# A change to a kernel

A Trainium2 kernel in Tile for eight cores. Each change is traced through the code before it is run; then its result is given, and at the end why.

## The inputs

From the reference program:

~~~python
kernel_name = 'mk_flamingo_gated_d1_seqx_r4_3d3011'
~~~

The reference program's inputs, by name, type and shape, before any split over the cores:

~~~text
x: bfloat16 [4, 512, 512]
ctx_1024: bfloat16 [4, 512, 256]
g_xattn: bfloat16 [1]
g_ffn: bfloat16 [1]
L0_xattn_in_proj_w: bfloat16 [512, 256]
L0_xattn_conv_w: bfloat16 [512, 4]
L0_xattn_conv_b: bfloat16 [512]
L0_xattn_x_proj_w: bfloat16 [48, 512]
L0_xattn_dt_proj_w: bfloat16 [512, 16]
L0_xattn_dt_proj_b: bfloat16 [512]
L0_xattn_A_log: bfloat16 [512, 16]
L0_xattn_D: bfloat16 [512]
L0_ffn_Wr: bfloat16 [32, 512]
L0_ffn_U: bfloat16 [32, 512, 16]
L0_ffn_V: bfloat16 [32, 16, 512]
L0_ffn_attr: bfloat16 [32, 32]
L0_ffn_Wa: bfloat16 [1, 32]
~~~

## The kernel

This version passes the check below.

~~~python
import functools
from types import SimpleNamespace
from concourse import bass, mybir
from concourse.libnrt import (
    TRN2_NUM_CORES_PER_NODE,
    PhysicalAddress,
    get_dma_mask_from_physical,
    logical_to_physical_core_id,
)
from concourse.masks import make_identity
from concourse.kernels.custom_comms.operand import DstId, remote_transfer
F32 = mybir.dt.float32
BF = mybir.dt.bfloat16
ALU = mybir.AluOpType
AF = mybir.ActivationFunctionType
NODE = TRN2_NUM_CORES_PER_NODE
L = 512
NCH = 3
OFF = (0, 256, 384)
WID = (256, 128, 128)
TBS = (128, 64, 64)
N = 16
NH = 4
def input_shard_spec():
    b = ("core_a", "core_b")
    return {
        "x": (b, None, None),
        "ctx_1024": (b, None, None),
        "L0_xattn_dt_proj_w": ("hbm", None),
        "L0_xattn_dt_proj_b": ("hbm",),
        "L0_xattn_A_log": ("hbm", None),
        "L0_xattn_D": ("hbm",),
    }
def _engines(mask, k):
    out, m = 0, 0
    for e in range(16):
        if mask >> e & 1 and m < k:
            out |= 1 << e
            m += 1
    assert m == k, (mask, k)
    return out
@functools.cache
def _plan(node_id_4):
    phys_of = [logical_to_physical_core_id(lg, node_id_4, trn_type="TRN2") for lg in range(NODE)]
    progs = {}
    for lg, ps in enumerate(phys_of):
        base = lg - lg % 8
        rank = lg % 8
        me, mate, root = ps, phys_of[base + (rank ^ 1)], phys_of[base]
        m_mate = get_dma_mask_from_physical(ps, mate)
        e_mate = _engines(m_mate, 8)
        e_self = _engines(get_dma_mask_from_physical(ps, ps) & ~e_mate, 8)
        e_root = _engines(get_dma_mask_from_physical(ps, root), 8)
        progs[ps] = (rank, (me, e_self), (mate, e_mate), (root, e_root))
    return tuple(progs[ph] for ph in range(NODE))
def kernel(tc, ins, outs):
    engines = {mybir.EngineType.PE, mybir.EngineType.Activation, mybir.EngineType.DVE,
               mybir.EngineType.Pool, mybir.EngineType.SP}
    with (
        tc.sbuf_pool(name="const", bufs=1) as cp,
        tc.sbuf_pool(name="work", bufs=6) as wp,
        tc.sbuf_pool(name="small", bufs=2) as sp,
        tc.psum_pool(name="psA", bufs=2) as psA,
        tc.psum_pool(name="psB", bufs=3) as psB,
        tc.psum_pool(name="psY", bufs=1) as psY,
        tc.manual_schedule(engines=engines),
    ):
        _emit(tc, ins, outs[0], cp, wp, sp, psA, psB, psY)
def _emit(tc, ins, out, cp, wp, sp, psA, psB, psY):
    nc = tc.nc
    V, S, G, T, SY = nc.vector, nc.scalar, nc.gpsimd, nc.tensor, nc.sync
    x, ctx = ins["x"], ins["ctx_1024"]
    P = "L0_xattn_"
    n_arms = NODE if _plan(0) == _plan(1) else 4 * NODE
    U32 = mybir.dt.uint32
    def cst(shape, dt, name):
        return cp.tile(shape, dt, name=name)
    def pa(shape, dt=F32):
        return psA.tile(shape, dt, name="pa")
    def pbt(shape, dt=F32):
        return psB.tile(shape, dt, name="pb")
    ctx_s = cst([128, 4, 256], BF, "ctx_s")
    w_s = cst([128, 4, 256], BF, "w_s")
    xp_s = cst([48, 512], BF, "xp_s")
    cw_s = cst([128, 4, 4], BF, "cw_s")
    cb_s = cst([128, 4], BF, "cb_s")
    dtw_s = cst([128, 2, 16], BF, "dtw_s")
    dtb_s = cst([128, 2], BF, "dtb_s")
    al_s = cst([128, 2, 16], BF, "al_s")
    D_s = cst([128, 2], BF, "D_s")
    gx_s = cst([128, 2], BF, "gx_s")
    xz_s = cst([128, 2, 512], BF, "xz_s")
    xr_s = cst([128, NCH, 512], BF, "xr_s")
    U_s = cst([128, 4, 512], BF, "U_s")
    V_s = cst([128, 4, 512], BF, "V_s")
    wr_s = cst([32, 512], BF, "wr_s")
    at_s = cst([32, 32], BF, "at_s")
    wa_s = cst([32, 1], BF, "wa_s")
    scr = nc.dram_tensor("c_rows", [N, L], BF)
    scrB = nc.dram_tensor("b_diag", [128, 4 * 64 * N], BF)
    S.dma_start(out=w_s[:], in_=ins[P + "in_proj_w"][:, :].rearrange("(t p) d -> p t d", p=128))
    SY.dma_start(out=ctx_s[:], in_=ctx[0].rearrange("(t p) d -> p t d", p=128))
    S.dma_start(out=cw_s[:], in_=ins[P + "conv_w"][:, :].rearrange("(t p) k -> p t k", p=128))
    SY.dma_start(out=xp_s[:], in_=ins[P + "x_proj_w"][:, :])
    SY.dma_start(out=dtw_s[:], in_=ins[P + "dt_proj_w"][:, :].rearrange("(t p) k -> p t k", p=128))
    SY.dma_start(out=cb_s[:], in_=ins[P + "conv_b"][:].rearrange("(t p) -> p t", p=128))
    SY.dma_start(out=dtb_s[:], in_=ins[P + "dt_proj_b"][:].rearrange("(t p) -> p t", p=128))
    SY.dma_start(out=al_s[:], in_=ins[P + "A_log"][:, :].rearrange("(t p) k -> p t k", p=128))
    SY.dma_start(out=D_s[:], in_=ins[P + "D"][:].rearrange("(t p) -> p t", p=128))
    warm = cst([128, 512], BF, "warm")
    V.memset(warm[:].bitcast(U32), 0)
    hs = SY.partition_id() % 2
    for t in range(2):
        SY.dma_start(out=xz_s[:, t, :], in_=x[0, bass.ds(hs * 256 + t * 128, 128), :])
    SY.dma_start(out=scrB[:, :].rearrange("p (a f) -> p a f", a=8), in_=warm[:].unsqueeze(1).broadcast_to([128, 8, 512]))
    SY.dma_start(out=wr_s[:], in_=ins["L0_ffn_Wr"][:, :])
    SY.dma_start(out=at_s[:], in_=ins["L0_ffn_attr"][:, :])
    SY.dma_start(out=wa_s[:], in_=ins["L0_ffn_Wa"][:, :].rearrange("o a -> a o"))
    for c in range(NCH):
        SY.dma_start(out=xr_s[:TBS[c], c, :], in_=x[0, bass.ds(hs * TBS[c] + OFF[c], TBS[c]), :])
    Uv = ins["L0_ffn_U"][:, :, :].rearrange("s (t p) r -> p t s r", p=128)
    def load_u(t):
        SY.dma_start(out=U_s[:, t, :].rearrange("p (s r) -> p s r", r=16), in_=Uv[:, t])
    for t in range(4):
        load_u(t)
    ident = cst([128, 128], BF, "ident")
    make_identity(nc, ident[:])
    G.dma_start(out=gx_s[:, 0:1], in_=ins["g_xattn"][:].unsqueeze(0).broadcast_to([128, 1]))
    G.dma_start(out=gx_s[:, 1:2], in_=ins["g_ffn"][:].unsqueeze(0).broadcast_to([128, 1]))
    S.preload_act_table_set("silu_and_others")
    pw = pbt([128, 512])
    for i in range(7):
        T.matmul(pw[:], warm[:, 0:128], warm[:], start=True, stop=True)
    idS = cst([128, 64], BF, "idS")
    G.tensor_tensor(idS[:], ident[:, 0:64], ident[:, 64:128], ALU.add)
    idN = cst([128, 64, NH], BF, "idN")
    G.tensor_copy(idN[:], idS[:].unsqueeze(2).broadcast_to([128, 64, NH]))
    mhalf = cst([128, 2], F32, "mhalf")
    V.memset(mhalf[:], -0.5)
    mone = cst([128, 1], F32, "mone")
    V.memset(mone[:], -1.0)
    eps = cst([128, 1], F32, "eps")
    V.memset(eps[:], 1e-5)
    ncmean = cst([128, 128], BF, "ncmean")
    V.memset(ncmean[:], -1.0 / 512)
    xin = cst([128, 4, 3 + L], BF, "xin")
    V.memset(xin[:, :, 0:3], 0.0)
    Wrc = cst([128, 4, 33], BF, "Wrc")
    V.memset(Wrc[:, :, 32:33], -1.0 / 512)
    big = cst([128, 2], F32, "big")
    V.memset(big[:], 1.0e30)
    hv = V.partition_id() % 2
    hg = G.partition_id() % 2
    Gt0 = cst([128, 8, 512], BF, "Gt0")
    Gt1 = cst([128, 4, 512], BF, "Gt1")
    Gt2 = cst([128, 4, 512], BF, "Gt2")
    Gt = [Gt0[:], Gt1[:], Gt2[:]]
    ctxT = cst([128, 2, 512], BF, "ctxT")
    wT = cst([128, 2, 512], BF, "wT")
    xpT = cst([128, 4, 48], BF, "xpT")
    dtT = cst([16, 2, 128], BF, "dtT")
    W2T = cst([128, 4, 256], BF, "W2T")
    cwf = cst([128, 4, 4], F32, "cwf")
    cbf = cst([128, 4], F32, "cbf")
    cdg = cst([128, 4, 4, 128], BF, "cdg")
    dtbf = cst([128, 2], F32, "dtbf")
    Df = cst([128, 2], F32, "Df")
    tg = cst([128, 2], F32, "tg")
    u = cst([128, 4, L], BF, "u")
    uo = cst([128, 2, L], BF, "uo")
    sz = cst([128, 2, L], BF, "sz")
    xd = cst([N, L], BF, "xd")
    BT = cst([128, 4, N], BF, "BT")
    dgB = cst([128, 4, 2, 64, 8], BF, "dgB")
    dgH = cst([128, 4, 64, NH], BF, "dgH")
    dgG = cst([128, 2, 64, NH], BF, "dgG")
    nA = cst([128, 2, N], F32, "nA")
    delta = cst([128, 2, L], F32, "delta")
    duP = cst([128, 2, 4, 256], BF, "duP")
    G.memset(duP[:].rearrange("p a b c -> p (a b c)").bitcast(U32), 0)
    duT = cst([128, 2, 2, 4, 128], BF, "duT")
    Cb = cst([128, N, L], BF, "Cb")
    mn = cst([128, 2, L], F32, "mn")
    Ddg = cst([128, 2, 128], BF, "Ddg")
    def tr_w(eh):
        q = pa([128, 2, 256], BF)
        for t in range(2):
            for d in range(2):
                T.transpose(q[:, d, t * 128:(t + 1) * 128], w_s[:, 2 * eh + t, d * 128:(d + 1) * 128], ident[:])
        V.tensor_copy(wT[:, :, eh * 256:(eh + 1) * 256], q[:])
    for d in range(2):
        q = pbt([128, 512], BF)
        for t in range(4):
            T.transpose(q[:, t * 128:(t + 1) * 128], ctx_s[:, t, d * 128:(d + 1) * 128], ident[:])
        S.copy(ctxT[:, d, :], q[:])
    tr_w(0)
    G.tensor_copy(cwf[:, 1:4], cw_s[:, 1:4])
    V.tensor_copy(cwf[:, 0:1], cw_s[:, 0:1])
    def mk_cdg(e):
        eng = V if e < 1 else G
        for k in range(4):
            eng.tensor_scalar(cdg[:, e, k, :], ident[:], cwf[:, e, k:k + 1], 1.0, ALU.mult, ALU.mult)
    def in_proj(e):
        q = pbt([128, 512])
        for d in range(2):
            T.matmul(q[:], wT[:, d, e * 128:(e + 1) * 128], ctxT[:, d, :], start=d == 0, stop=d == 1)
        if e == 0:
            S.copy(xin[:, e, 3:], q[:])
        else:
            V.tensor_copy(xin[:, e, 3:], q[:])
    def conv(e):
        q = pbt([128, 512])
        for k in range(4):
            T.matmul(q[:], cdg[:, e, k, :], xin[:, e, k:k + L], start=k == 0, stop=k == 3)
        S.activation(u[:, e, :], q[:], AF.Silu, bias=cbf[:, e:e + 1])
    mk_cdg(0)
    in_proj(0)
    tr_w(1)
    G.tensor_copy(cbf[:], cb_s[:])
    in_proj(1)
    mk_cdg(1)
    mk_cdg(2)
    mk_cdg(3)
    G.tensor_copy(dtbf[:], dtb_s[:])
    G.tensor_copy(Df[:], D_s[:])
    q = pa([128, 4, 48], BF)
    for e in range(4):
        T.transpose(q[:, e, :], xp_s[:, e * 128:(e + 1) * 128], ident[0:48, 0:48])
    S.copy(xpT[:], q[:])
    q = pa([16, 2, 128], BF)
    for e in range(2):
        T.transpose(q[:, e, :], dtw_s[:, e, :], ident[:])
    S.copy(dtT[:], q[:])
    st6 = cst([128, 2, 6], F32, "st6")
    mvz = cst([128, 2, 2], F32, "mvz")
    rz = cst([128, 2], F32, "rz")
    nmz = cst([128, 2], F32, "nmz")
    mrz = cst([128, 2], F32, "mrz")
    sg = cst([128, 2, L], BF, "sg")
    def z_stats(t):
        V.bn_stats(st6[:, t, :], xz_s[:, t, :])
        V.bn_aggr(mvz[:, t, :], st6[:, t, :])
    def z_rstd():
        V.tensor_scalar(rz[:], mvz[:, :, 1], 1e-5, None, ALU.add)
        G.tensor_tensor(rz[:], rz[:], mhalf[:], ALU.pow)
        G.tensor_tensor(mrz[:], mvz[:, :, 0], rz[:], ALU.mult)
        G.tensor_scalar(nmz[:], mrz[:], -1.0, 1.0, ALU.mult, ALU.mult)
    def z_silu(t):
        S.activation(sg[:, t, :], xz_s[:, t, :], AF.Silu, scale=rz[:, t:t + 1], bias=nmz[:, t:t + 1])
    def z_scale(t):
        G.tensor_scalar(sz[:, t, :], sg[:, t, :], tg[:, 0:1], 1.0, ALU.mult, ALU.mult)
    z_stats(0)
    z_stats(1)
    z_rstd()
    in_proj(2)
    conv(0)
    in_proj(3)
    for k in range(2):
        q = pa([128, 2, 256])
        for j in range(2):
            T.matmul(q[:, j, :], xp_s[0:16, (2 * k + j) * 128:(2 * k + j + 1) * 128],
                     dtT[:].rearrange("p a b -> p (a b)"), start=True, stop=True)
        V.tensor_copy(W2T[:, 2 * k:2 * k + 2], q[:])
    S.activation(tg[:], gx_s[:], AF.Tanh)
    z_silu(0)
    conv(1)
    for e in range(2):
        G.tensor_scalar(Ddg[:, e, :], ident[:], Df[:, e:e + 1], 1.0, ALU.mult, ALU.mult)
    conv(2)
    z_silu(1)
    conv(3)
    S.preload_act_table_set("natural_log_exp_and_others")
    pd = {}
    H = [slice(0, 256), slice(256, 512)]
    def dt_mm(e):
        pd[e] = pa([128, L])
        for k in range(3):
            T.matmul(pd[e][:], W2T[:, k, e * 128:(e + 1) * 128], u[:, k, :], start=k == 0, stop=False, skip_group_check=True)
    def dt_mm_last(e):
        for c in range(2):
            T.matmul(pd[e][:, H[c]], W2T[:, 3, e * 128:(e + 1) * 128], u[:, 3, H[c]], start=False, stop=True, skip_group_check=True)
    def sp_min(e, sl, eng=V):
        eng.tensor_scalar(mn[:, e, sl], pd[e][:, sl], dtbf[:, e:e + 1], 60.0, ALU.add, ALU.min)
    def sp_act(e, sl):
        S.activation(mn[:, e, sl], mn[:, e, sl], AF.Exp)
        S.activation(mn[:, e, sl], mn[:, e, sl], AF.Ln, bias=1.0)
    sixty = cst([128, 1], F32, "sixty")
    G.memset(sixty[:], 60.0)
    s_b = cst([128, 2], F32, "s_b")
    G.tensor_scalar(s_b[:], dtbf[:], -1.0, 60.0, ALU.mult, ALU.add)
    def sp_relu(e, sl):
        S.activation(mn[:, e, sl], pd[e][:, sl], AF.Relu, scale=-1.0, bias=s_b[:, e:e + 1])
    def sp_act2(e, sl):
        S.activation(mn[:, e, sl], mn[:, e, sl], AF.Exp, scale=-1.0, bias=sixty[:])
        S.activation(mn[:, e, sl], mn[:, e, sl], AF.Ln, bias=1.0)
    def sp_max(e, sl):
        V.scalar_tensor_tensor(delta[:, e, sl], pd[e][:, sl], dtbf[:, e:e + 1], mn[:, e, sl], ALU.add, ALU.max)
    def mk_du(e, c, eng, hr):
        blk = slice(0, 4) if c is None else slice(2 * c, 2 * c + 2)
        sl = slice(0, L) if c is None else H[c]
        eng.tensor_tensor(
            duP[:, e, blk].rearrange("p i (q k) -> p i q k", k=64)[:, :, 0:4:3, :],
            delta[:, e, sl].rearrange("p (i h k) -> p i h k", h=2, k=64),
            u[:, bass.ds(hr * 2 + e, 1), sl].rearrange("p o (i h k) -> p (o i) h k", h=2, k=64), ALU.mult)
    qT = {}
    def tr_duT(e, c, al=pbt):
        qT[(e, c)] = q = al([128, 2, 2, 128], BF)
        for i in range(2):
            for h in range(2):
                T.transpose(q[:, h, i, :], duP[:, e, 2 * c + i, h * 128:(h + 1) * 128], ident[:])
    def cp_duT(e, c, eng):
        eng(duT[:, e, :, 2 * c:2 * c + 2], qT.pop((e, c))[:])
    def mk_dgH(c):
        for lb in range(2 * c, 2 * c + 2):
            V.tensor_tensor(dgH[:, lb], idN[:], BT[:, lb, 0:NH].unsqueeze(1).broadcast_to([128, 64, NH]), ALU.mult)
    def mk_dgG():
        for lb in range(2):
            G.tensor_tensor(dgG[:, lb], idN[:], BT[:, lb, NH:2 * NH].unsqueeze(1).broadcast_to([128, 64, NH]), ALU.mult)
    def diag(lb, n0, n1):
        if n1 <= NH:
            return dgH[:, lb, :, n0:n1]
        if n1 <= 2 * NH and lb < 2:
            return dgG[:, lb, :, n0 - NH:n1 - NH]
        return dgB[:, lb, n0 // 8, :, n0 % 8:n0 % 8 + n1 - n0]
    dt_mm(0)
    dt_mm_last(0)
    q = pbt([128, 4, N])
    for lb in range(4):
        for e in range(4):
            T.matmul(q[:, lb, :], u[:, e, lb * 128:(lb + 1) * 128], xpT[:, e, 16:32], start=e == 0, stop=e == 3)
    px16 = pbt([N, L])
    for e in range(4):
        T.matmul(px16[:], xpT[:, e, 32:48], u[:, e, :], start=e == 0, stop=e == 3)
    dt_mm(1)
    dt_mm_last(1)
    sp_min(0, H[0])
    sp_act(0, H[0])
    sp_min(0, H[1])
    V.tensor_copy(BT[:], q[:])
    for hf in range(2):
        SY.dma_start(
            out=bass.AP(tensor=scrB, offset=hf * 64 * 4 * 64 * N, ap=[[4 * 64 * N + 8, 64], [512, 8], [1, 8]]),
            in_=BT[hf * 64:(hf + 1) * 64].rearrange("p b (h n) -> p (b h) n", h=2))
    mk_dgH(0)
    S.activation(nA[:], al_s[:], AF.Exp)
    G.tensor_scalar(nA[:], nA[:], -1.0, 1.0, ALU.mult, ALU.mult)
    S.copy(xd[:], px16[:])
    sp_act(0, H[1])
    SY.dma_start(out=scr[:, :], in_=xd[:])
    def ld_diag(lb0, lb1, h):
        SY.dma_start(
            out=dgB[:, lb0:lb1, h].rearrange("p b l n -> p b (l n)"),
            in_=scrB[:, :].rearrange("p (b h f) -> p b h f", b=4, h=2)[:, lb0:lb1, h])
    def ld_c(n0, n1, sl):
        SY.dma_start(out=Cb[:, n0:n1, sl], in_=scr[n0:n1, sl].unsqueeze(0).broadcast_to([128, n1 - n0, sl.stop - sl.start]))
    ld_c(0, 4, H[0])
    ld_diag(0, 2, 1)
    ld_diag(2, 3, 1)
    ld_c(4, 8, H[0])
    ld_c(8, 12, slice(0, 384))
    ld_c(12, N, slice(0, 384))
    ld_diag(3, 4, 1)
    ld_diag(2, 4, 0)
    ld_c(0, 8, H[1])
    ld_c(8, N, slice(384, L))
    sp_max(0, H[0])
    mk_du(0, 0, V, hv)
    mk_dgH(1)
    G.tensor_copy(uo[:], u[:, bass.ds(hg * 2, 2), :])
    mk_dgG()
    for t in range(2):
        z_scale(t)
    SY.dma_start(out=V_s[:], in_=ins["L0_ffn_V"][:, :, :].rearrange("s r h -> (s r) h").rearrange("(t p) h -> p t h", p=128))
    units = [(0, n, 2, 0, 256) for n in range(0, 8, 2)]
    units += [(0, n, 1, 0, 384) for n in range(8, N)]
    units += [(1, n, 2, 0, 256) for n in range(0, N, 2)]
    units += [(0, n, 4, 256, 384) for n in range(0, 8, 4)]
    units += [(1, n, 4, 256, 384) for n in range(0, N, 4)]
    units += [(e, n, 4, 384, 512) for e in range(2) for n in range(0, N, 4)]
    NU = len(units)
    pbs, dAs, hcs = {}, {}, {}
    a0 = cst([128, 2, 2, N], F32, "a0")
    a0h = cst([128, 2, 2, N], BF, "a0h")
    hA = [cst([128, 8 + 8 * e, 256], BF, f"hA{e}") for e in range(2)]
    hD = cst([128, 8, 384], BF, "hD")
    dC = cst([128, 8, 128], F32, "dC")
    fresh = set()
    hC = [[cdg[:].rearrange("p a b c -> p (a b) c"), xin[:].rearrange("p a b -> p (a b)")[:, 0:N * 128].rearrange("p (a b) -> p a b", a=N)],
          [cst([128, N, 128], BF, f"hC1{k}")[:] for k in range(2)]]
    dH = [cst([128, 2, 8, 128], F32, "dH0"), cst([128, 2, N, 128], F32, "dH1")]
    def hid(e, n0, n1, lo):
        if lo > 256 or (lo and (e or n0 < 8)):
            return hC[e][OFF.index(lo) - 1][:, n0:n1, :]
        if e == 0 and n0 >= 8:
            return hD[:, n0 - 8:n1 - 8, :]
        return hA[e][:, n0:n1, :]
    dn = cst([128, 2, 2, N], F32, "dn")
    def carry_dn(e):
        V.tensor_tensor(dn[:, e], nA[:, e, :].unsqueeze(1).broadcast_to([128, 2, N]),
                        delta[:, e, OFF[1]:L:128].unsqueeze(2).broadcast_to([128, 2, N]), ALU.mult)
    def carry_a(e):
        S.activation(a0[:, e], dn[:, e], AF.Exp)
    def carry(e, k, n0, n1):
        lo = 0 if k == 0 or (e == 0 and n0 >= 8) else OFF[1]
        V.tensor_tensor(a0h[:, e, k, n0:n1], a0[:, e, k, n0:n1], hid(e, n0, n1, lo)[:, :, OFF[k + 1] - 1 - lo], ALU.mult)
    def cut_at(e, *cols):
        st = cols[1] - cols[0] if len(cols) > 1 else 1
        S.copy(delta[:, e, cols[0]:cols[-1] + 1:st], big[:, 0:len(cols)])
        fresh.update((e, col) for col in cols)
    def b_mm(i):
        e, n, cnt, lo, hi = units[i]
        w = hi - lo
        pbs[i] = q = pbt([128, 512])
        qv = q[:, 0:cnt * w].rearrange("p (j l) -> p j l", j=cnt)
        for lb in range(lo // 128, hi // 128):
            for h in range(2):
                o = lb * 128 - lo + h * 64
                if cnt == 1:
                    T.matmul(q[:, o:o + 64], duT[:, e, h, lb, :], diag(lb, n, n + 1).rearrange("p l n -> p (l n)"), start=True, stop=True)
                else:
                    T.matmul(qv[:, :, o:o + 64], duT[:, e, h, lb, :], diag(lb, n, n + cnt).rearrange("p l n -> p n l"),
                             start=True, stop=lo == 0, skip_group_check=True)
        if lo:
            T.matmul(qv[:, :, 0], ident[:], a0h[:, e, OFF.index(lo) - 1, n:n + cnt], start=False, stop=True, skip_group_check=True)
    def exps(i):
        e, n, cnt, lo, hi = units[i]
        if lo:
            return
        if cnt == 1:
            dAs[i] = d = wp.tile([128, 512], F32, name="dA", bufs=5)
            S.activation(d[:, 0:hi], delta[:, e, 0:hi], AF.Exp, scale=nA[:, e, n:n + 1])
        else:
            dAs[i] = d = wp.tile([128, 512], F32, name="dA", bufs=5)
            assert e == 0 or (1, 0) in fresh
            for j in range(2):
                S.activation(d[:, H[j]], delta[:, e, H[0]], AF.Exp, scale=nA[:, e, n + j:n + j + 1])
    def exps_hi(e, n):
        assert (e, 384) in fresh and (e == 0 or (e, 256) in fresh)
        S.activation(dH[e][:, :, n, :], delta[:, e, H[1]].rearrange("p (c l) -> p c l", c=2), AF.Exp, scale=nA[:, e, n:n + 1])
    def exps_c2(n):
        assert (0, 384) in fresh
        S.activation(dC[:, n - 8, :], delta[:, 0, OFF[2]:L], AF.Exp, scale=nA[:, 0, n:n + 1])
    def zero0(n):
        V.memset(dH[0][:, 0, n:n + 4, 0], 0.0)
        if n:
            fresh.add((0, 256))
    def scan(i):
        e, n, cnt, lo, hi = units[i]
        q = pbs.pop(i)
        w = hi - lo
        h = hid(e, n, n + cnt, lo).rearrange("p j l -> p (j l)")
        if lo == 0:
            d = dAs.pop(i)[:, 0:cnt * w]
        elif e == 0 and n >= 8:
            d = dC[:, n - 8:n - 4, :].rearrange("p j l -> p (j l)")
        else:
            assert (e, lo) in fresh or i == 20
            d = dH[e][:, OFF.index(lo) - 1, n:n + 4, :].rearrange("p j l -> p (j l)")
        for sl in H if e == 0 and cnt == 2 else [slice(0, cnt * w)]:
            V.tensor_tensor_scan(h[:, sl], d[:, sl], q[:, sl], 0.0, ALU.mult, ALU.add)
    def hcm(i):
        e, n, cnt, lo, hi = units[i]
        w = hi - lo
        hcs[i] = t = wp.tile([128, 512], BF, name="hc", bufs=6)
        G = nc.vector if i in (19, 25, NU - 1) else nc.gpsimd
        G.tensor_tensor(t[:, 0:cnt * w].rearrange("p (j l) -> p j l", j=cnt), hid(e, n, n + cnt, lo), Cb[:, n:n + cnt, lo:hi], ALU.mult)
    pys = {}
    left = {}
    def parts(i):
        e, n, cnt, lo, hi = units[i]
        return [(e, k) for k in range(NCH) if lo <= OFF[k] < hi]
    for i in range(NU):
        for ek in parts(i):
            left[ek] = left.get(ek, 0) + units[i][2]
    done_py = []
    def y_begin(e, c):
        if e == 0:
            t = psY.tile([128, L], F32, name="py0")
            T.matmul(t[:], Ddg[:, e, :], uo[:, e, :], start=True, stop=False, skip_group_check=True)
            for k in range(NCH):
                pys[(0, k)] = t[:, OFF[k]:OFF[k] + WID[k]]
            pys["all"] = t
        else:
            w = WID[c]
            t = psY.tile([128, w], F32, name="py1")
            T.matmul(t[:], Ddg[:, e, :], uo[:, e, OFF[c]:OFF[c] + w], start=True, stop=False, skip_group_check=True)
            pys[(e, c)] = t[:]
    def y_mm(i):
        e, n, cnt, lo, hi = units[i]
        w = hi - lo
        t = hcs.pop(i)
        ek = parts(i)
        for k in ek:
            if k not in pys:
                y_begin(*k)
            left[k] -= cnt
            if left[k] == 0:
                done_py.append(k)
        dst = pys["all"][:, lo:hi] if len(ek) > 1 else pys[ek[0]]
        for j in range(cnt):
            T.matmul(dst, ident[:], t[:, j * w:(j + 1) * w], start=False, stop=left[ek[0]] == 0 and j == cnt - 1, skip_group_check=True)
    y2 = [cst([128, 2, 2, TBS[c]], BF, f"y2_{c}") for c in range(NCH)]
    yr = [cst([128, 4, TBS[c]], BF, f"yr_{c}") for c in range(NCH)]
    o_s = cst([128, NCH, 512], BF, "o_s")
    yc = mn[:, 0, :]
    def y_cp(c):
        assert left[(0, c)] == 0
        S.copy(yc[:, OFF[c]:OFF[c] + WID[c]], pys[(0, c)])
    def y_end0(c):
        sl = slice(OFF[c], OFF[c] + WID[c])
        G.tensor_tensor(
            y2[c][:, :, 0, :], yc[:, sl].rearrange("p (b l) -> p b l", b=2),
            sz[:, 0, sl].rearrange("p (b l) -> p b l", b=2), ALU.mult)
    def y_end(e, c):
        assert left[(e, c)] == 0
        sl = slice(OFF[c], OFF[c] + WID[c])
        V.tensor_tensor(
            y2[c][:, :, e, :], pys[(e, c)].rearrange("p (b l) -> p b l", b=2),
            sz[:, e, sl].rearrange("p (b l) -> p b l", b=2), ALU.mult)
    WrT = cst([128, 4, 32], BF, "WrT")
    UM = cst([128, 512], BF, "UM")
    Uc = cst([128, 4, 512], BF, "Uc")
    awb = cst([128, 32], F32, "awb")
    xrT = cst([128, NCH, 4, 128], BF, "xrT")
    def set_wr():
        q = pa([128, 4, 32], BF)
        for t in range(4):
            T.transpose(q[:, t, :], wr_s[:, t * 128:(t + 1) * 128], ident[0:32, 0:32])
        S.copy(WrT[:], q[:])
    def set_wrc():
        q = pa([128, 4, 32])
        for t in range(4):
            T.matmul(q[:, t, :], ident[:], WrT[:, t, :], start=True, stop=False)
            for k in range(4):
                T.matmul(q[:, t, :], ncmean[:], WrT[:, k, :], start=False, stop=k == 3)
        S.copy(Wrc[:, :, 0:32], q[:])
    um = {}
    def set_um(k):
        if k == 0:
            um["q"] = pa([128, 512])
        for t in range(2 * k, 2 * k + 2):
            T.matmul(um["q"][:], ncmean[:], U_s[:, t, :], start=t == 0, stop=t == 3)
        if k:
            S.copy(UM[:], um["q"][:])
    def set_uc(t):
        V.tensor_tensor(Uc[:, t, :], U_s[:, t, :], UM[:], ALU.add)
    atT = cst([32, 32], BF, "atT")
    def set_at():
        q = pa([32, 32], BF)
        T.transpose(q[:], at_s[:], ident[0:32, 0:32])
        S.copy(atT[:], q[:])
    def set_aw():
        q = pa([128, 32])
        T.matmul(q[:], wa_s[:].broadcast_to([32, 128]), atT[:], start=True, stop=True)
        S.activation(awb[:], q[:], AF.Exp, scale=-1.0)
        S.activation(awb[:], awb[:], AF.Ln, bias=1.0)
        S.activation(awb[:], awb[:], AF.Exp, scale=-1.0)
        G.tensor_scalar(awb[:], awb[:], 0.2, 1.0, ALU.mult, ALU.mult)
    def set_xrT(c):
        tp = TBS[c]
        q = pa([128, 4, 128], BF)
        for t in range(4):
            T.transpose(q[:, t, 0:tp], xr_s[:tp, c, t * 128:(t + 1) * 128], ident[:tp, :tp])
        S.copy(xrT[:, c, :, 0:tp], q[:, :, 0:tp])
    def ffn(c):
        st = {}
        last = c == NCH - 1
        al = pbt if last else pa
        tp = TBS[c]
        def s0a():
            st["ps"] = ps = al([128, 33])[:tp]
            for t in range(4):
                T.matmul(ps, xrT[:, c, t, 0:tp], Wrc[:, t, :], start=t == 0, stop=False, skip_group_check=True)
        def s0b():
            st["px"] = px = psY.tile([128, 512], F32, name="px")[:tp]
            T.matmul(px, ident[:tp, :tp], xr_s[:tp, c, :], start=True, stop=False, skip_group_check=True)
        def s0c():
            if last:
                st["ph"] = psY.tile([128, 512], F32, name="py0")[:tp]
            else:
                st["ph"] = pa([128, 512])[:tp]
            for t in range(4):
                T.matmul(st["ph"], xrT[:, c, t, 0:tp], Uc[:, t, :], start=t == 0, stop=False, skip_group_check=True)
        def s1():
            ps, ph = st["ps"], st["ph"]
            def add_h():
                for t in range(4):
                    T.matmul(ph, yr[c][:, t, :], Uc[:, t, :], start=False, stop=t == 3, skip_group_check=True)
            for t in range(4):
                T.matmul(ps, yr[c][:, t, :], Wrc[:, t, :], start=False, stop=t == 3, skip_group_check=True)
            if c == 1:
                add_h()
                s0b()
            px = st["px"]
            for t in range(4):
                T.matmul(px[:, t * 128:(t + 1) * 128], yr[c][:, t, :], ident[:], start=False, stop=t == 3, skip_group_check=True)
            if c != 1:
                add_h()
        def tile(shape, dt, name, **kw):
            return sp.tile([128] + shape, dt, name=name, **kw)[:tp]
        def s2():
            nm = tile([1], F32, "nm")
            st["m8"] = m8 = tile([8], F32, "m8")
            if last:
                S.copy(nm, st["ps"][:, 32:33])
                V.max(m8, st["ps"][:, 0:32])
            else:
                V.max(m8, st["ps"][:, 0:32])
                S.copy(nm, st["ps"][:, 32:33])
            sd = tile([32], F32, "sd")
            V.tensor_scalar(sd, st["ps"][:, 0:32], m8[:, 0:1], None, ALU.subtract)
            sq = tile([512], BF, "sq", bufs=1)
            ssq = tile([1], F32, "ssq")
            S.activation(sq, st["px"], AF.Square, bias=nm, accum_out=ssq)
            st["r"] = r = tile([1], F32, "r")
            lv = tile([1], F32, "lv")
            S.activation(lv, ssq, AF.Ln, scale=1.0 / 512, bias=eps[:tp])
            S.activation(r, lv, AF.Exp, scale=-0.5)
            st["ex"] = ex = tile([32], F32, "ex")
            st["Z"] = Z = tile([1], F32, "Z")
            S.activation(ex, sd, AF.Exp, scale=r, accum_out=Z)
            st["rt"] = rt = tile([1], F32, "rt")
            S.activation(rt, r, AF.Copy, scale=tg[:tp, 1:2])
            if c:
                st["x1"] = x1 = tile([512], F32, "x1")
                S.copy(x1, st["px"])
        def s2b():
            st["phs"] = phs = tile([512], BF, "phs", bufs=1)
            S.copy(phs, st["ph"])
        def s3():
            em = tile([32], F32, "em")
            sm = tile([1], F32, "sm")
            V.scalar_tensor_tensor(em, st["ps"][:, 0:32], st["m8"][:, 1:2], st["ex"], ALU.is_ge, ALU.mult, accum_out=sm)
            st["sm"], st["em"] = sm, em
            if c:
                mk_w(em)
                s3b()
            else:
                s3b()
                k1()
                k2()
                k4()
                k5()
                emk = tile([32], F32, "emk")
                V.tensor_scalar(emk, em, st["k"], None, ALU.mult)
                mk_w(emk)
        def s3b():
            jk = tile([32], F32, "jk")
            st["ga"] = ga = tile([1], F32, "ga")
            V.scalar_tensor_tensor(jk, st["em"], 1.0, awb[:tp], ALU.mult, ALU.mult, accum_out=ga)
        def mk_w(em):
            st["w"] = w = tile([512], BF, "w")
            for k in range(2 if last else 1):
                ws = H[k] if last else slice(0, 512)
                ns = (ws.stop - ws.start) // 16
                (V if c else G).tensor_tensor(
                    w[:, ws].rearrange("p (s r) -> p s r", r=16),
                    (st["ph"] if c else st["phs"])[:, ws].rearrange("p (s r) -> p s r", r=16),
                    em[:, ws.start // 16:ws.start // 16 + ns].unsqueeze(2).broadcast_to([tp, ns, 16]), ALU.mult)
        def s4():
            if last:
                st["wv"], st["pv"] = [], [(pbt([128, 256])[:tp], H[j]) for j in range(2)]
                for k in range(2):
                    q = pa([128, 2, 128], BF)[:, :, 0:tp]
                    for m in range(2):
                        T.transpose(q[:, m, :], st["w"][:, (2 * k + m) * 128:(2 * k + m + 1) * 128], ident[:tp, :tp])
                    wv = sp.tile([128, 2, 128], BF, name="wv")[:, :, 0:tp]
                    S.copy(wv, q)
                    st["wv"].append(wv)
                return
            q = pa([128, 4, 128], BF)[:, :, 0:tp]
            for m in range(4):
                T.transpose(q[:, m, :], st["w"][:, m * 128:(m + 1) * 128], ident[:tp, :tp])
            st["wv"] = wv = sp.tile([128, 4, 128], BF, name="wv")[:, :, 0:tp]
            S.copy(wv, q)
        def k1():
            st["den"] = den = tile([1], F32, "den")
            V.tensor_scalar(den, st["Z"], 1e-8, st["sm"], ALU.mult, ALU.add)
        def k2():
            st["rd"] = rd = tile([1], F32, "rd")
            V.reciprocal(rd, st["den"])
        def k4():
            st["t2"] = t2 = tile([1], F32, "t2")
            V.tensor_scalar(t2, st["ga"], st["rd"], 0.9, ALU.mult, ALU.add)
        def k5():
            st["k"] = k = tile([1], F32, "k")
            V.tensor_scalar(k, st["t2"], st["rd"], st["rt"], ALU.mult, ALU.mult)
        def s4b():
            wv = st["wv"]
            if last:
                for k in range(2):
                    for pv, sl in st["pv"]:
                        for m in range(2):
                            T.matmul(pv, wv[k][:, m, :], V_s[:, 2 * k + m, sl], start=k == m == 0, stop=k == m == 1, skip_group_check=True)
            elif c:
                pv = pa([128, 512])[:tp]
                for m in range(4):
                    T.matmul(pv, wv[:, m, :], V_s[:, m, :], start=m == 0, stop=m == 3)
                st["pv"] = [(pv, slice(0, 512))]
            else:
                for m in range(4):
                    T.matmul(st["px"], wv[:, m, :], V_s[:, m, :], start=False, stop=m == 3, skip_group_check=True)
        def s5():
            if c == 0:
                S.copy(o_s[:tp, c, :], st["px"])
                return
            for pv, sl in st["pv"]:
                V.scalar_tensor_tensor(o_s[:tp, c, sl], pv, st["k"], st["x1"][:, sl], ALU.mult, ALU.add)
        return SimpleNamespace(**{f.__name__: f for f in (s0a, s0b, s0c, s1, s2, s2b, s3, s4, k1, k2, k4, k5, s4b, s5)})
    with tc.collective(replica_groups=[list(range(8))], shared_outs=[t[:] for t in yr + [Gt0, Gt1, Gt2]], sems=2 * NCH + 1) as cc:
        def send(c):
            for arm in tc.SwitchCoreId([mybir.EngineType.Pool], n=n_arms):
                rank, me, mate, root = _plan(arm.node_id_4 & 1)[arm.pa.phys]
                h = rank % 2
                ts = []
                for (dst, eng), blk in ((me, h), (mate, 1 - h)):
                    pad = PhysicalAddress.from_phys(dst)
                    ts.append(remote_transfer(
                        dst_ids=[DstId(rid=pad.rid, pnc=pad.pnc)], dma_engine_mask=eng,
                        remote_sem=cc.sems[c].sem,
                        src=y2[c][:, blk, :, :], dst=yr[c][:, 2 * h:2 * h + 2, :]))
                cc.remote_dma_fused(ts)
        def recv(c):
            cc.wait_inc(cc.sems[c], 16, acquire=[yr[c][:]])
        def gather(c, parts):
            tp = TBS[c]
            for arm in tc.SwitchCoreId([mybir.EngineType.Pool, mybir.EngineType.SP], n=n_arms):
                rank, me, mate, root = _plan(arm.node_id_4 & 1)[arm.pa.phys]
                pad = PhysicalAddress.from_phys(root[0])
                for sl, sem in parts:
                    cc.remote_dma_fused([remote_transfer(
                        dst_ids=[DstId(rid=pad.rid, pnc=pad.pnc)], dma_engine_mask=root[1],
                        remote_sem=cc.sems[sem].sem,
                        src=o_s[:tp, c, sl], dst=Gt[c][:, rank, sl] if tp == 128 else Gt[c][(rank % 2) * 64:(rank % 2) * 64 + 64, rank // 2, sl])])
                if rank == 0:
                    for sl, sem in parts:
                        cc.wait_inc(cc.sems[sem], 64, acquire=[Gt[c][:, :, sl]])
                        for h in range(2 if tp == 128 else 1):
                            SY.dma_start(
                                out=out[:, OFF[c] + h * 128:OFF[c] + (h + 1) * 128, sl].rearrange("b p f -> p b f"),
                                in_=Gt[c][:, h::2, sl] if tp == 128 else Gt[c][:, :, sl])
        f0, f1, f2 = ffn(0), ffn(1), ffn(2)
        side = {}
        def at(i, fn, *a):
            side.setdefault(i, []).append((fn, a))
        FL = slice(0, 512)
        at(1, sp_relu, 1, FL)
        at(1, sp_act2, 1, FL)
        at(5, sp_max, 1, FL)
        at(5, carry_dn, 1)
        at(3, carry_a, 0)
        at(3, cut_at, 0, 384)
        at(6, mk_du, 1, None, V, hv)
        at(7, tr_duT, 1, 0, pa)
        at(8, cp_duT, 1, 0, S.copy)
        at(8, carry_a, 1)
        at(8, cut_at, 1, 0)
        at(8, cut_at, 1, 256, 384)
        at(9, tr_duT, 1, 1, pa)
        at(10, cp_duT, 1, 1, S.copy)
        for n in range(8):
            at(10 + n, exps_hi, 0, n)
            at(24 + n // 2, exps_c2, 8 + n)
        for n in range(N):
            at(min(17 + n // 2, 23), exps_hi, 1, n)
        at(5, set_wr)
        at(5, set_at)
        at(8, set_wrc)
        at(8, set_aw)
        for c in range(NCH):
            at(11 + 2 * c, set_xrT, c)
        at(12, set_um, 0)
        at(12, set_um, 1)
        for t in range(4):
            at(16 + t // 2, set_uc, t)
        at(20, zero0, 0)
        at(21, zero0, 4)
        at(14, carry, 0, 0, 0, 8)
        at(20, carry, 1, 0, 0, 16)
        at(23, carry, 0, 1, 0, 8)
        at(23, carry, 0, 1, 8, 16)
        at(26, carry, 1, 1, 0, 16)
        at(17, f0.s0a)
        at(18, f0.s0b)
        at(19, f0.s0c)
        at(22, y_end, 1, 0)
        at(22, send, 0)
        at(24, recv, 0)
        at(24, f0.s1)
        at(24, f0.s2)
        at(24, f0.s2b)
        at(25, f0.s3)
        at(27, f0.s4)
        at(28, f0.s4b)
        at(28, f0.s5)
        at(27, y_end, 1, 1)
        at(27, send, 1)
        at(29, gather, 0, [(FL, 3)])
        at(27, f1.s0a)
        at(28, f1.s0c)
        at(29, recv, 1)
        at(29, f1.s1)
        at(31, f1.s2)
        at(32, f1.s3)
        at(33, f1.k1)
        at(33, f1.k2)
        at(33, f2.s0c)
        tr_duT(0, 0)
        cp_duT(0, 0, V.tensor_copy)
        sp_max(0, H[1])
        b_mm(0)
        exps(0)
        carry_dn(0)
        scan(0)
        hcm(0)
        mk_du(0, 1, V, hv)
        b_mm(1)
        exps(1)
        exps(2)
        tr_duT(0, 1)
        cp_duT(0, 1, S.copy)
        b_mm(2)
        exps(3)
        done = 0
        for i in range(1, NU):
            for k in done_py:
                if k[0] == 0:
                    y_cp(k[1])
                    at(i + 1, y_end0, k[1])
            done_py.clear()
            if i + 3 < NU:
                exps(i + 3)
            for fn, a in side.get(i, ()):
                fn(*a)
            if i + 2 < NU:
                b_mm(i + 2)
            scan(i)
            hcm(i)
            lag = 4 if i < 12 else 3 if i < 18 else 1 if i in (20, 26) else 2
            while done <= i - lag:
                y_mm(done)
                done += 1
        f2.s0a()
        f2.s0b()
        y_mm(NU - 2)
        f1.s4()
        y_mm(NU - 1)
        y_end(1, 2)
        send(2)
        f1.k4()
        f1.k5()
        f1.s4b()
        f1.s5()
        recv(2)
        gather(1, [(slice(0, 512), 4)])
        f2.s1()
        f2.s2()
        f2.s3()
        f2.k1()
        f2.k2()
        f2.s4()
        f2.k4()
        f2.k5()
        f2.s4b()
        f2.s5()
        gather(2, [(H[0], 5), (H[1], 6)])
~~~

## The check

Each version is built for the chip and then run in the instruction-level simulator with its race detector on. The run must end, and the outputs must be finite and agree with the reference within bounds. A version can fail by a data race, a semaphore race, a deadlock, NaN or inf, wrong values, a read of memory that it has not written, or a refusal by the build. The simulator fills memory that was never written with NaN and refuses most reads of bytes that still belong to an earlier tile. Tile gives a tile its slot at its first write; tiles of one tag take their slots in the order in which the code first writes them, while other ready work may be reordered; a deadlock over slots is found when the kernel is built.

## Change 1, to the kernel above

~~~diff
--- before.py
+++ after.py
@@ -601,14 +601,13 @@
         def s2():
             nm = tile([1], F32, "nm")
             st["m8"] = m8 = tile([8], F32, "m8")
+            sd = tile([32], F32, "sd")
             if last:
                 S.copy(nm, st["ps"][:, 32:33])
-                V.max(m8, st["ps"][:, 0:32])
-            else:
-                V.max(m8, st["ps"][:, 0:32])
+            V.max(m8, st["ps"][:, 0:32])
+            V.tensor_scalar(sd, st["ps"][:, 0:32], m8[:, 0:1], None, ALU.subtract)
+            if not last:
                 S.copy(nm, st["ps"][:, 32:33])
-            sd = tile([32], F32, "sd")
-            V.tensor_scalar(sd, st["ps"][:, 0:32], m8[:, 0:1], None, ALU.subtract)
             sq = tile([512], BF, "sq", bufs=1)
             ssq = tile([1], F32, "ssq")
             S.activation(sq, st["px"], AF.Square, bias=nm, accum_out=ssq)
@@ -636,13 +635,13 @@
                 mk_w(em)
                 s3b()
             else:
+                k1()
                 s3b()
-                k1()
                 k2()
                 k4()
                 k5()
                 emk = tile([32], F32, "emk")
-                V.tensor_scalar(emk, em, st["k"], None, ALU.mult)
+                V.tensor_scalar(emk, em, st["num"], st["rr"], ALU.mult, ALU.mult)
                 mk_w(emk)
         def s3b():
             jk = tile([32], F32, "jk")
@@ -680,11 +679,14 @@
             st["rd"] = rd = tile([1], F32, "rd")
             V.reciprocal(rd, st["den"])
         def k4():
-            st["t2"] = t2 = tile([1], F32, "t2")
-            V.tensor_scalar(t2, st["ga"], st["rd"], 0.9, ALU.mult, ALU.add)
+            st["num"] = num = tile([1], F32, "num")
+            V.tensor_scalar(num, st["den"], 0.9, st["ga"], ALU.mult, ALU.add)
         def k5():
+            st["rr"] = rr = tile([1], F32, "rr")
+            V.tensor_scalar(rr, st["rd"], st["rd"], st["rt"], ALU.mult, ALU.mult)
+        def k6():
             st["k"] = k = tile([1], F32, "k")
-            V.tensor_scalar(k, st["t2"], st["rd"], st["rt"], ALU.mult, ALU.mult)
+            V.tensor_tensor(k, st["num"], st["rr"], ALU.mult)
         def s4b():
             wv = st["wv"]
             if last:
@@ -706,7 +708,7 @@
                 return
             for pv, sl in st["pv"]:
                 V.scalar_tensor_tensor(o_s[:tp, c, sl], pv, st["k"], st["x1"][:, sl], ALU.mult, ALU.add)
-        return SimpleNamespace(**{f.__name__: f for f in (s0a, s0b, s0c, s1, s2, s2b, s3, s4, k1, k2, k4, k5, s4b, s5)})
+        return SimpleNamespace(**{f.__name__: f for f in (s0a, s0b, s0c, s1, s2, s2b, s3, s4, k1, k2, k4, k5, k6, s4b, s5)})
     with tc.collective(replica_groups=[list(range(8))], shared_outs=[t[:] for t in yr + [Gt0, Gt1, Gt2]], sems=2 * NCH + 1) as cc:
         def send(c):
             for arm in tc.SwitchCoreId([mybir.EngineType.Pool], n=n_arms):
@@ -790,19 +792,19 @@
         at(24, f0.s2)
         at(24, f0.s2b)
         at(25, f0.s3)
-        at(27, f0.s4)
-        at(28, f0.s4b)
-        at(28, f0.s5)
+        at(26, f0.s4)
+        at(26, f1.s0c)
+        at(27, f0.s4b)
+        at(27, f0.s5)
         at(27, y_end, 1, 1)
         at(27, send, 1)
         at(29, gather, 0, [(FL, 3)])
-        at(27, f1.s0a)
-        at(28, f1.s0c)
+        at(28, f1.s0a)
         at(29, recv, 1)
         at(29, f1.s1)
-        at(31, f1.s2)
-        at(32, f1.s3)
-        at(33, f1.k1)
+        at(30, f1.s2)
+        at(31, f1.s3)
+        at(32, f1.k1)
         at(33, f1.k2)
         at(33, f2.s0c)
         tr_duT(0, 0)
@@ -821,6 +823,7 @@
         cp_duT(0, 1, S.copy)
         b_mm(2)
         exps(3)
+        early = (carry, carry_a, carry_dn, zero0, cut_at, cp_duT, exps_hi, exps_c2)
         done = 0
         for i in range(1, NU):
             for k in done_py:
@@ -831,9 +834,13 @@
             if i + 3 < NU:
                 exps(i + 3)
             for fn, a in side.get(i, ()):
-                fn(*a)
+                if fn in early:
+                    fn(*a)
             if i + 2 < NU:
                 b_mm(i + 2)
+            for fn, a in side.get(i, ()):
+                if fn not in early:
+                    fn(*a)
             scan(i)
             hcm(i)
             lag = 4 if i < 12 else 3 if i < 18 else 1 if i in (20, 26) else 2
@@ -849,6 +856,7 @@
         send(2)
         f1.k4()
         f1.k5()
+        f1.k6()
         f1.s4b()
         f1.s5()
         recv(2)
@@ -861,6 +869,7 @@
         f2.s4()
         f2.k4()
         f2.k5()
+        f2.k6()
         f2.s4b()
         f2.s5()
         gather(2, [(H[0], 5), (H[1], 6)])
~~~

### Trace

1. The hunks, in order.
   - `s2`: tile `sd` is requested earlier. The subtraction now follows `V.max` directly, and for c<2 `S.copy(nm, ...)` comes after it. It touches `ps`, `m8`, `sd` and `nm`.
   - `s3` for c=0: `k1()` moves ahead of `s3b()`, and `emk` is built from `st["num"]` and `st["rr"]`.
   - `k4`, `k5`, `k6`: the tags `t2` and `k` give way to `num`, `rr` and `k` in pool `small` (bufs=2, [128,1] fp32).
   - The namespace gains `k6`.
   - `at` table: f0.s4 moves 27→26, f0.s4b and f0.s5 28→27, f1.s0c 28→26, f1.s0a 27→28, f1.s2 31→30, f1.s3 32→31, f1.k1 33→32. Tag `pa` (2 banks) is affected.
   - `early` tuple: the side work is split in two, early functions before `b_mm(i+2)` and the rest after it.
   - Calls to `f1.k6()` and `f2.k6()` are added.

2. `s2`. `sd` reads `m8[:, 0:1]`, written by `V.max` one line above, and `ps`, completed in `s1`. `nm` is written before `S.activation(sq, ..., bias=nm)` in every branch. Vector reads and the Scalar read of bank `ps` are ordered by Tile, which serializes two engines on one bank. One PSUM tensor input with a pointer scalar in SBUF is legal. No fault here.

3. Algebra and names. The old value is `(ga*rd + 0.9)*rd*rt`. The new one is `(den*0.9 + ga) * (rd*rd*rt)`; with rd = 1/den this equals (ga + 0.9 den)·rt/den², the same number. For c=0, `k1` reads `Z` (written in `s2`) and `sm` (written by the scalar_tensor_tensor that opens `s3`, with `st["sm"]` set before the branch). `ga` is set in `s3b`, before `k4`. `rr` is set in `k5`, before `emk`. f0 has no reader of `st["k"]`, since `s5` returns early for c == 0. For f1, `k6` stands before `s5`; for f2 likewise. Two fp32 pointer scalars share a dtype, as the Trainium skill's page on DVE scalar operands requires. Sound.

4. Tag `pa` with two slots, by first write: f0.ps (i=17), f0.ph (19), f0.s4's `q` (26), f1.ph (26), f1.ps (28), f1.s4's `q` (after the loop), f1.s4b's `pv`, f2.s4's two `q`. Could a slot wait on a reader issued later? The last reader of f0.ps is in `s3` at 25, ahead of `q` at 26. f0.ph was last read by `s2b` at 24, ahead of f1.ph. `q` at 26 is read by `S.copy(wv, q)` in the same call, ahead of f1.ps at 28. f1.ph and f1.ps are last read in f1.s3 at 31, ahead of f1.s4. No circular wait.

5. Tag `px`: f0's `px` is last read in `f0.s5`, now at 27; f1's comes from `s0b` within `f1.s1` at 29. Tag `py0`: f2.s0c at 33; y_cp(2) runs at i=32 after y_mm(29) at i=31. Ordered.

6. Within step 27: `f0.s4b`, `f0.s5`, then `y_end(1,1)` and `send(1)`. y_mm(25) is done by i=26, because lag 1 at 26 gives done ≤ 25, so the assert on `left` holds. f0.s4 at 26 reads `w` made in f0.s3 at 25. Fine.

7. Now the split loop. Unit indices: 0–3 are (0,n,2,0,256), 4–11 are (0,n,1,0,384), 12–19 are (1,n,2,0,256), 20–21 are e=0 at 256, 22–25 are e=1 at 256, 26–33 are at 384. At any i, the early items are issued first, then `b_mm(i+2)`, then the others. Where an index holds both kinds and an early item consumes a late one, the order is reversed. Each index with early items is checked:
   - i=3: `carry_a(0)` and `cut_at(0,384)`, both early; `dn[:,0]` comes from `carry_dn(0)` before the loop. Kept.
   - i=8: `cp_duT(1,0)` reads the transpose from 7, so `qT[(1,0)]` exists. Kept.
   - i=10: `cp_duT(1,1)` follows `tr_duT` at 9. Kept.
   - i=14, 20, 23, 26: `carry` reads scans of earlier iterations and `a0`, written at 3 and 8. Kept.
   - i=5: `at(5, sp_max, 1, FL)` is followed by `at(5, carry_dn, 1)`. `carry_dn` is in `early`; `sp_max` is not.

8. Does `carry_dn(1)` need `sp_max(1, FL)`? It reads `delta[:, e, OFF[1]:L:128]` with e=1, that is, columns 256 and 384 of `delta[:, 1]`. The writers of `delta` are `sp_max` and `cut_at`. Calls before the loop are `sp_max(0, H[0])` and `sp_max(0, H[1])`, both with e=0. `cut_at` runs at i=3 with e=0, and at i=8 with e=1. The only earlier-intended writer of `delta[:, 1]` is `sp_max(1, FL)` at i=5, now issued after `carry_dn(1)`. Nothing at i=1..4 writes there: `sp_relu` and `sp_act2` at 1 write `mn`.

9. Could the scheduler reverse it? The dependency hook follows the order in which the code writes the accesses: the read comes first, so the later write becomes write-after-read and must wait for it. Both are Vector instructions and the kernel runs under `tc.manual_schedule(engines=engines)` with DVE listed. So the read precedes the write on every schedule. Could the build refuse the read for want of a slot? `delta` is one tile whose e=0 half was written before the loop, so it has its slot. Are those bytes left over from another tile? `delta` has its own tag in a bufs=1 pool; the columns are simply never written, and the simulator holds NaN there.

10. Where it leads: `dn[:, 1]` becomes nA times NaN, `carry_a(1)` at 8 takes Exp of it, `carry(1,0)` at 20 puts it into `a0h`, and `b_mm` for units 22–25 would add it into the scans. The NaN on the way is a consequence of the unwritten read, which comes first.

11. Remaining place: asserts on `fresh`. exps(12) at i=9 needs (1,0), added at 8. exps_hi(0) at 10 needs (0,384), added at 3. exps_hi(1) at 17 needs (1,256) and (1,384), added at 8. They hold.

12. Weighing: the `s2` reorder, the algebra and the slot rotation close. The reversal at i=5 is certain on every schedule: `carry_dn(1)` reads columns 256 and 384 of `delta[:, 1]` before any instruction has written them. The forecast is a read of never-written memory, with NaN as its downstream form.

Verdict before the run: it reads memory that it has not written, or goes out of bounds (chance of passing: 3 in 100).

### Result

The version read memory that it had not written, or went out of bounds.

~~~text
concourse.bass_interp.WorkerFailure: Worker process crashed during simulation: 1 (exit code 1), 2 (exit code 1), 3 (exit code 1), 4 (exit code 1), 5 (exit code 1), 6 (exit code 1), 7 (exit code 1), 8 (exit code 1)
Worker 1 raised RuntimeError: Attempt to read data for sbuf tensor delta_218 (id: 57) accessed memory that's uninitialized
(The other workers' errors are in this exception's `raised`, and on stderr.)
~~~

## Trying a fix

Steps 7 and 8 found it. The uninitialized `delta_218` in worker 1's message is the tile `delta`: `carry_dn(1)` at index 5 reads columns 256 and 384 of its e=1 half before `sp_max(1, FL)`. Taking `carry_dn` out of `early` restores producer before consumer; `carry_a(1)` needs `dn` only at 8.

~~~diff
--- before.py
+++ after.py
@@ -824,5 +824,5 @@
         b_mm(2)
         exps(3)
-        early = (carry, carry_a, carry_dn, zero0, cut_at, cp_duT, exps_hi, exps_c2)
+        early = (carry, carry_a, zero0, cut_at, cp_duT, exps_hi, exps_c2)
         done = 0
         for i in range(1, NU):
~~~

Both calls at index 5 now fall in the late loop, in table order, so `sp_max` fills `delta[:, 1]` before `carry_dn` reads it and before `cut_at` overwrites columns at 8. No other early item uses a late item of its own index, and `b_mm(7)` needs neither call. No tile is added. The remaining risk is a second fault hidden in the moved `f0` and `f1` stages, whose slot order in `pa` appears sound. Chance of passing: 88 in 100.

The patched version passed the check.

The run bears out the cause, and the patch cures the fault: `sp_max` again writes `delta[:, 1]` before `carry_dn(1)` reads it. All that it gives up is issuing `carry_dn(1)` ahead of `b_mm(7)`; the rest of the change stays. The code shows no other reversed pair. The moved `f0` and `f1` stages passed together, and none was tested alone. The patched version was not run on a chip.

## Why change 1 failed

The deciding rule is that Tile takes dependencies from program order, so a read issued ahead of its producer makes the producer a write after the read, and the read is not held back for it. Before the change, one loop ran each side list whole, in the order in which `at` had filled it, which kept the producer first.

On a chip the read would return leftover SBUF contents and spoil `a0`, hence the carries of e = 1; not run.

The trace in hindsight. Step 8 decided it, with step 7 finding the reversed pair and step 9 ruling out a reordering. Step 7's "Each index with early items is checked" is false: its list leaves out 11 to 13, 15 to 19, 21, 22, 24, 25 and 27. Step 11 covers the `exps_hi` entries among them in part; `zero0` at 20 and 21 and `exps_c2` at 24 to 27 go unexamined. Those are harmless: `zero0` and `exps_c2` use bytes settled in earlier iterations. Step 10 stops at units 22–25; `carry(1, 1)` at 26 would take the NaN into units 30–33 too. The patched version keeps all the other edits, so its pass clears the `s2` reorder, the `k4` to `k6` algebra and the moved `ffn` calls together under the simulator.

To carry over. When a list of steps is split into an early and a late pass, check for each index that no step moved early reads or overwrites what a late step listed before it writes, as `carry_dn` reads what `sp_max` writes, or overwrites what such a step still reads. Check also that nothing run between the two passes needs a late step of that index.
